# Expert phase: results copied out of PSUM and sent to DRAM one expert tile at a time instead of one quad at a time

A Trainium2 kernel in raw Bass, reviewed for correctness before it was run.

## The reference

~~~python
import numpy as np
import jax
import jax.numpy as jnp
def _softmax(x, axis=-1):
    return jax.nn.softmax(x, axis=axis)
def _gelu(x):
    return jax.nn.gelu(x, approximate=True)
def _silu(x):
    return jax.nn.silu(x)
def _sigmoid(x):
    return jax.nn.sigmoid(x)
def _layernorm(x, axis=-1, eps=1e-05):
    m = jnp.mean(x, axis=axis, keepdims=True)
    v = jnp.var(x, axis=axis, keepdims=True)
    return (x - m) / jnp.sqrt(v + eps)
def _scatter_add(tgt, idx, src, axis=0):
    return tgt.at[idx].add(src)
def _segment_sum(src, seg, n):
    return jax.ops.segment_sum(src, seg, n)
kernel_name = 'mk_adj_ffn_d1_adj_r2_2e9622'
def setup_inputs(seed: int=0):
    np.random.seed(seed)
    _w = jnp.asarray
    def _rec_inputs():
        import jax
        import jax.numpy as jnp
        _gk = jax.random.key(seed)
        x = -0.0005207 + 1.001 * jax.random.normal(jax.random.fold_in(_gk, 1), (64, 128, 128), jnp.float32)
        _w = (1.0 + jnp.arange(128, dtype=jnp.float32)) ** (-0.5)
        _w = _w / _w.mean()
        _pij = jnp.clip(0.0625 * _w[:, None] * _w[None, :], 0.0, 1.0)
        _a = jax.random.uniform(jax.random.fold_in(_gk, 2), (64, 128, 128)) < _pij
        adj = _a.astype(jnp.int32)
        return (x, adj)
    x, adj = _rec_inputs()
    def _L0_gnn_setup():
        import jax, jax.numpy as jnp
        import numpy as np
        ALPHA = 0.2
        NEG_INF = -9000000000000000.0
        key = jax.random.key(seed)
        k_h, k_adj, k_W, k_a = jax.random.split(key, 4)
        B, N, Din, Dout = (8, 512, 128, 128)
        h = jax.random.normal(k_h, (B, N, Din), dtype=jnp.float32)
        adj = jax.random.randint(k_adj, (B, N, N), 0, 2, dtype=jnp.int32)
        W = jax.random.normal(k_W, (Dout, Din), dtype=jnp.float32) * (1.0 / np.sqrt(Din))
        lim = np.float32(1.414 * np.sqrt(6.0 / (2 * Dout + 1)))
        a = jax.random.uniform(k_a, (2 * Dout, 1), dtype=jnp.float32, minval=-lim, maxval=lim)
        return {'h': h, 'adj': adj, 'W': W, 'a': a}
    _L0_gnn_all = _L0_gnn_setup()
    _L0_gnn_in = {k: v for k, v in _L0_gnn_all.items() if k in ('W', 'a')}
    del _L0_gnn_all
    def _L0_ffn_setup():
        import jax, jax.numpy as jnp
        import numpy as np
        D_MODEL = 128
        N_EXPERTS = 16
        HIDDEN = 256
        SCALE = 0.02
        key = jax.random.key(seed)
        ks = jax.random.split(key, 5)
        x = jax.random.normal(ks[0], (4, 4096, D_MODEL), dtype=jnp.float32)
        gate_w = jax.random.normal(ks[1], (D_MODEL, N_EXPERTS), dtype=jnp.float32) * SCALE
        gate_b = jnp.zeros((N_EXPERTS,), dtype=jnp.float32)
        w1 = jax.random.normal(ks[2], (N_EXPERTS, D_MODEL, HIDDEN), dtype=jnp.float32) * SCALE
        w2 = jax.random.normal(ks[3], (N_EXPERTS, D_MODEL, HIDDEN), dtype=jnp.float32) * SCALE
        w3 = jax.random.normal(ks[4], (N_EXPERTS, HIDDEN, D_MODEL), dtype=jnp.float32) * SCALE
        return {'x': x, 'gate_w': gate_w, 'gate_b': gate_b, 'w1': w1, 'w2': w2, 'w3': w3}
    _L0_ffn_all = _L0_ffn_setup()
    _L0_ffn_in = {k: v for k, v in _L0_ffn_all.items() if k in ('gate_w', 'gate_b', 'w1', 'w2', 'w3')}
    del _L0_ffn_all
    return {'x': x, 'adj': adj, 'L0_gnn_W': _L0_gnn_in['W'], 'L0_gnn_a': _L0_gnn_in['a'], 'L0_ffn_gate_w': _L0_ffn_in['gate_w'], 'L0_ffn_gate_b': _L0_ffn_in['gate_b'], 'L0_ffn_w1': _L0_ffn_in['w1'], 'L0_ffn_w2': _L0_ffn_in['w2'], 'L0_ffn_w3': _L0_ffn_in['w3']}
def reference(x, adj, L0_gnn_W, L0_gnn_a, L0_ffn_gate_w, L0_ffn_gate_b, L0_ffn_w1, L0_ffn_w2, L0_ffn_w3):
    import jax
    import jax.numpy as jnp
    def _L0_gnn_ref(h, adj, W, a):
        import jax, jax.numpy as jnp
        import numpy as np
        ALPHA = 0.2
        NEG_INF = -9000000000000000.0
        Wh = jnp.einsum('bnd,fd->bnf', h, W)
        F_ = Wh.shape[-1]
        a1 = a[:F_, 0]
        a2 = a[F_:, 0]
        src = Wh @ a1
        dst = Wh @ a2
        e = src[:, :, None] + dst[:, None, :]
        e = jnp.where(e > 0, e, ALPHA * e)
        e = jnp.where(adj > 0, e, NEG_INF)
        attention = jax.nn.softmax(e, axis=-1)
        h_prime = jnp.einsum('bij,bjf->bif', attention, Wh)
        return h_prime
    def _L0_ffn_ref(x, gate_w, gate_b, w1, w2, w3):
        import jax, jax.numpy as jnp
        import numpy as np
        D_MODEL = 128
        N_EXPERTS = 16
        HIDDEN = 256
        SCALE = 0.02
        n_experts = w1.shape[0]
        logits = jnp.einsum('bsd,de->bse', x, gate_w) + gate_b
        probs = jax.nn.softmax(logits, axis=-1)
        top_probs, top_idx = jax.lax.top_k(probs, 2)
        top_probs = top_probs / jnp.sum(top_probs, axis=-1, keepdims=True)
        dispatch = jnp.sum(jax.nn.one_hot(top_idx, n_experts, dtype=x.dtype) * top_probs[..., None], axis=-2)
        h1 = jnp.einsum('bsd,edh->bseh', x, w1)
        h2 = jnp.einsum('bsd,edh->bseh', x, w2)
        hidden = jax.nn.silu(h1) * h2
        expert_out = jnp.einsum('bseh,eho->bseo', hidden, w3)
        return jnp.einsum('bseo,bse->bso', expert_out, dispatch)
    x = x + _L0_gnn_ref(_layernorm(x, axis=-1), adj, L0_gnn_W, L0_gnn_a)
    x = x + _L0_ffn_ref(_layernorm(x, axis=-1), L0_ffn_gate_w, L0_ffn_gate_b, L0_ffn_w1, L0_ffn_w2, L0_ffn_w3)
    return x
_drawn_inputs = setup_inputs
def setup_inputs(seed=0):
    import zlib
    import numpy as np
    out = dict(_drawn_inputs(seed))
    spreads = {'L0_ffn_gate_b': (0.0, 0.8)}
    factors = {'L0_ffn_gate_w': 8.0, 'L0_ffn_w1': 8.0, 'L0_ffn_w2': 8.0, 'L0_ffn_w3': 8.0}
    for name, (base, spread) in spreads.items():
        noise = np.random.default_rng([zlib.crc32(name.encode()), seed]).standard_normal(out[name].shape)
        drawn = base * np.exp(spread * noise) if base else spread * noise
        out[name] = jnp.asarray(drawn.astype(out[name].dtype))
    for name, factor in factors.items():
        out[name] = (out[name] * factor).astype(out[name].dtype)
    return out
~~~

## The kernel before

This version passed the check below.

Parts that the change does not touch are left out, as marked.

~~~python
import concourse.bass as bass
from concourse import mybir
from contextlib import ExitStack
F32 = mybir.dt.float32
BF16 = mybir.dt.bfloat16
I32 = mybir.dt.int32
U32 = mybir.dt.uint32
ALU = mybir.AluOpType
ACT = mybir.ActivationFunctionType
AX = mybir.AxisListType
def gat_moe_kernel(nc: bass.Bass, x, adj, gnn_w, gnn_a, gate_w, gate_b, w1, w2, w3, out):
    NG, N, D = x.shape
    P = 128
    assert N == P and D == P
    GG = 4
    NI = NG // GG
    NE = gate_w.shape[1]
    HID = w1.shape[2]
    HC = HID // P
    SLOPE, EPS = 0.2, 1e-5
    MASKED = 9e15 / SLOPE
    NSEG = 2
    TS = NG // NSEG
    IS = NI // NSEG
    QT = 4
    NT = -(-(2 * TS + NE - 1) // QT) * QT
    QS = NT // QT
    NQ = NSEG * QS
    ZC = NT // IS
    assert ZC * IS == NT
    DW = D + 1
    YB = 8
    CG = TS // QT
    CB = NQ - 3 * CG // 2
    assert CB % 2 == 0 and CB < NQ - YB
    xs = [nc.dram_tensor(f"sorted_rows{s}", (NT * P, DW), F32, kind="Internal").ap() for s in range(NSEG)]
    ys = [nc.dram_tensor(f"token_rows{s}", ((NT + 2 * TS) * P, D), F32, kind="Internal").ap() for s in range(NSEG)]
    ctx = ExitStack()
    with ctx:
        def sb(name, shape, dt=F32):
            return ctx.enter_context(nc.sbuf_tensor(name, shape, dt))
        def sem(name):
            return ctx.enter_context(nc.semaphore(name))
        X = sb("X", [P, NG, D])
        H2 = sb("H2", [P, NG, DW])
        DEST = sb("DEST", [P, NQ * QT], U32)
        W12 = sb("W12", [P, NE * 2 * HID])
        W3 = sb("W3", [P, NE * HC * D])
        LG = sb("LG", [P, NG, NE])
        GATE = sb("GATE", [P, 2, NG])
        ROW = sb("ROW", [P, NSEG, 2, TS], U32)
        EID = sb("EID", [1, NSEG * NT], I32)
# ... lines 53 to 87 left out
        TE = TS * NE
# ... lines 89 to 115 left out
        bank = [ctx.enter_context(nc.psum_tensor(f"bank{i}", [P, 512], F32)) for i in range(8)]
# ... lines 117 to 145 left out
        yo_ready, dest_ready, dest_steps = sem("yo_ready"), sem("dest_ready"), sem("dest_steps")
        y_sent = [sem(f"y_sent{i}") for i in range(YB)]
        y_in = [sem(f"y_in{i}") for i in range(4)]
        part_ready, res_ready = sem("part_ready"), sem("res_ready")
        out_stored = [sem(f"out_stored{i}") for i in range(4)]
        block = ctx.enter_context(nc.Block())
        def later(n, least):
            return not isinstance(n, int) or n >= least
        def phases(eng, iteration, route):
            def peeled(i):
# ... lines 156 to 171 left out
        def experts(engine, q):
            _, values = nc.values_load_multi_w_load_instructions(
                EID[0:1, bass.ds(q * QT, QT)], engines=(engine,), min_val=0, max_val=NE - 1,
                skip_runtime_bounds_check_because="a count over NE - 1 experts")
            return list(values)
        def group_beside(q):
            n = q - CB
            return 2 * (n // 3) + n % 3 if n >= 0 and n % 3 < 2 else None
        x_v = x.rearrange("g n d -> n g d")
        adj_v = adj.rearrange("g n m -> n g m")
        out_v = out.rearrange("g n d -> n g d")
        @block.sync
        def _(sp):
            def load_group(i, par):
                if later(i, 2):
                    sp.wait_ge(mask_ready, i - 1)
                    sp.wait_ge(bn1, i - 1)
                sp.dma_start(X[:, bass.ds(i * GG, GG), :], x_v[:, bass.ds(i * GG, GG), :]).then_inc(loaded[par], 16)
                sp.dma_start(adj_t[:, par, :].rearrange("p (g m) -> p g m", g=GG),
                             adj_v[:, bass.ds(i * GG, GG), :]).then_inc(loaded[par], 16)
            def zero_rows(s, c):
                sp.dma_start(xs[s][bass.ds(c * ZC * P, ZC * P), :].rearrange("(t p) n -> p t n", p=P), zeros[:]).then_inc(zeroed[s], 16)
            def keep(k, par):
                sp.wait_ge(h2_ready, k + 1)
                sp.dma_start(H2[:, bass.ds(k * GG, GG), 0:D],
                             h2[:, par, :].rearrange("p (g d) -> p g d", d=D)).then_inc(h2_kept[par], 16)
            w12 = W12[:].rearrange("p (e k h) -> p e k h", e=NE, k=2)
            def load_expert(e):
                for k, w in enumerate((w1, w2)):
                    sp.dma_start(w12[:, bass.ds(e, 1), k, :],
                                 w[bass.ds(e, 1), :, :].rearrange("e d h -> d e h")).then_inc(weights_in, 16)
                sp.dma_start(W3[:, bass.ds(e * (HC * D), HC * D)].rearrange("p (c o) -> p c o", c=HC),
                             w3[bass.ds(e, 1), :, :].rearrange("e (c p) o -> p (e c) o", p=P)).then_inc(weights_in, 16)
            load_group(0, 0)
            sp.dma_start(Wg[:], gnn_w).then_inc(small_in, 16)
# ... lines 207 to 237 left out
            def load_quad(s, n, par):
                if later(n, 2):
                    sp.wait_ge(xs_turned, n - 1)
                    sp.wait_ge(dest_ready, n - 1)
                if later(n, 1):
                    sp.wait_ge(xs_in, 16 * n)
                sp.dma_start(xs_t[:, par, :, :],
                             xs[s][bass.ds((n - s * QS) * QT * P, QT * P), :].rearrange("(t p) n -> p t n", p=P))\
                  .then_inc(xs_in, 16)
            def load_results(s, j, b, after=None):
                if after is not None:
                    sp.wait_ge(res_ready, after + 1)
                sp.dma_start(got[b].rearrange("p k c d -> p k (c d)"),
                             ys[s][bass.ds((j - s * CG) * (QT * 2 * P) + NT * P, QT * 2 * P), :]
                             .rearrange("(k p c) d -> p k (c d)", p=P, c=2)).then_inc(y_in[b], 16)
            def store_group(j, b):
                sp.wait_ge(res_ready, j + 1)
                sp.dma_start(out_v[:, bass.ds(j * QT, QT), :], res[b]).then_inc(out_stored[b], 16)
            def results_there(s):
                for b in range(YB):
                    sp.wait_ge(y_sent[b], 16 * QT * len(range(b, QS * (s + 1), YB)))
            def load_up(q, after_third=None):
                for k, e in enumerate(experts(mybir.EngineType.SP, q)):
                    if later(q, 1):
                        sp.wait_ge(up_done, q * QT + k - (QT - 1))
                    sp.dma_start(w_t[:, k, :], W12[:, bass.ds(e * (2 * HID), 2 * HID)]).then_inc(w_in[k], 16)
                    if k == 2 and after_third is not None:
                        after_third()
            def loads(n, s, par, after_third=None):
                load_quad(s, n + 2, par)
                load_up(n + 1, after_third)
# ... lines 269 to 273 left out
            load_quad(0, 1, 1)
            with sp.Fori(0, (QS - 2) // 2) as r:
                n = r * 2
                loads(n, 0, 0)
                loads(n + 1, 0, 1)
            sp.wait_ge(eid_ready, NSEG)
            sp.wait_ge(scattered[1], 16 * 2 * TS)
            with sp.Fori(0, (CB - (QS - 2)) // 2) as r:
                n = r * 2 + (QS - 2)
                loads(n, 1, 0)
                loads(n + 1, 1, 1)
            results_there(0)
            for b in range(2):
                load_results(0, b, b)
            for n in range(CB, NQ - 1):
                j = group_beside(n - 1)
                store = None if j is None else lambda: store_group(j, j % 2)
                if n < NQ - 2:
                    loads(n, 1, n % 2, store)
                else:
                    load_up(n + 1, store)
                if j is not None and j + 2 < CG:
                    load_results(0, j + 2, j % 2, after=j)
            store_group(CG - 1, 1)
# ... lines 298 to 307 left out
            for b in range(4):
                sp.wait_ge(out_stored[b], 16 * ((CG // 2 if b < 2 else 0) + CG // 4))
        @block.tensor
        def _(pe):
# ... lines 312 to 323 left out
            def iteration(i, par, has=lambda k: True):
                if has(2):
                    j = i - 2
                    if later(j, 1):
                        pe.wait_ge(probT_ready, j)
                    pe.wait_ge(exp_done, (j + 1) * GG)
                    turn(TP, lambda g: prob[:, par, g * N:(g + 1) * N], prob_turned)
                if has(4):
                    k = i - 4
                    pe.wait_ge(h2T_ready, k + 1)
                    if later(k, 1):
                        pe.wait_ge(logits_ready, k)
                    for g in range(GG):
# ... lines 337 to 339 left out
                if has(2):
                    pe.wait_ge(probT_ready, j + 1)
                    pe.wait_ge(wh_ready, j + 1)
                    if later(j, 1):
                        pe.wait_ge(x2_ready, j)
                    for g in range(GG):
# ... lines 346 to 348 left out
                if has(0):
                    pe.wait_ge(h_ready, i + 1)
                    if later(i, 1):
                        pe.wait_ge(hT_ready, i)
                    turn(TH, lambda g: h[:, par, g * D:(g + 1) * D], h_turned)
                if has(3):
                    k = i - 3
                    pe.wait_ge(h2_ready, k + 1)
                    if later(k, 1):
                        pe.wait_ge(h2T_ready, k)
                    turn(TH2, lambda g: h2[:, 1 - par, g * D:(g + 1) * D], h2_turned)
                if has(0):
                    pe.wait_ge(hT_ready, i + 1)
                    if later(i, 1):
                        pe.wait_ge(em_ready, i)
                    nc.tensor.matmul(E[:], dst_w[:], hT[:, par, :], start=True, stop=False)
                    for g in range(GG):
                        ins = nc.tensor.matmul(E[:, g * N:(g + 1) * N], hT[:, par, g * N:(g + 1) * N], src_w[:],
                                               start=False, stop=(g == GG - 1))
                    ins.then_inc(e_done, 1)
                    if later(i, 1):
                        pe.wait_ge(wh_ready, i)
                    for g in range(GG):
                        ins = nc.tensor.matmul(WH[:, g * D:(g + 1) * D], hT[:, par, g * N:(g + 1) * N], WgT[:],
                                               start=True, stop=True)
                    ins.then_inc(wh_done, 1)
            def route(s):
                pe.wait_ge(r_chosen, s + 1)
                tab = chosen[:].rearrange("p (t e) -> p t e", e=NE)
                for e in range(NE):
                    ins = nc.tensor.matmul(LO[0:TS, 64 + e:65 + e], tab[:, :, e], ones_bf[:, 0:1], start=True, stop=True)
                ins.then_inc(r_counted, 1)
                pe.wait_ge(r_cnt, 2 * s + 1)
                nc.tensor.matmul(LO[:, 128:128 + NE], ones_bf[0:TS, :], cnt[:], start=True, stop=True).then_inc(r_total, 1)
                pe.wait_ge(r_cnt, 2 * s + 2)
                nc.tensor.matmul(RT[:, 0:TE], before_bf[:], chosen[:], start=True, stop=False)
                nc.tensor.matmul(RT[:, 0:TE], ones_bf[0:TS, :], cnt_b[:], start=False, stop=True).then_inc(r_pos, 1)
                pe.wait_ge(r_read, s + 1)
            phases(pe, iteration, route)
            XP, H, O = bank[0], bank[1:5], bank[5:7]
            pe.wait_ge(weights_in, 48 * NE)
            pe.wait_ge(eid_ready, NSEG)
            pe.wait_ge(rows_ready, 2 * NSEG)
            def turn_rows(q, par):
                pe.wait_ge(xs_in, 16 * (q + 1))
                if later(q, 1):
                    pe.wait_ge(xT_ready, q)
                turn(XP, lambda k: xs_t[:, par, k, 0:D], xs_turned)
            def up(q, par, k):
                pe.wait_ge(w_in[k], 16 * (q + 1))
                if k == 0:
                    pe.wait_ge(xT_ready, q + 1)
                if later(q, 1):
                    pe.wait_ge(hid_ready, q * QT + k - (QT - 1))
                for m in range(2 * HC):
                    ins = nc.tensor.matmul(H[k][:, m * P:(m + 1) * P], w_t[:, k, m * P:(m + 1) * P],
                                           xT[:, par, k * P:(k + 1) * P], start=True, stop=True)
                ins.then_inc(up_done, 1)
            def down(q, par, k, e):
                pe.wait_ge(hid_ready, q * QT + k + 1)
                if k == 0 and later(q, 2):
                    pe.wait_ge(yo_ready, q - 1)
                for c in range(HC):
                    ins = nc.tensor.matmul(O[par][:, k * D:(k + 1) * D], hidT[:, k, c * P:(c + 1) * P],
                                           W3[:, bass.ds(e * (HC * D) + c * D, D)], start=(c == 0), stop=(c == HC - 1))
                ins.then_inc(down_done, 1)
            def quad(q, par, e_last, e, last=False):
                for k in range(QT):
                    up(q, par, k)
                    if k == 1 and not last:
                        turn_rows(q + 1, 1 - par)
                    if k >= 2:
                        down(q, par, k - 2, e[k - 2])
                    elif e_last is not None:
                        down(q - 1, 1 - par, k + 2, e_last[k + 2])
            def load_experts(q):
                return experts(mybir.EngineType.PE, q)
            turn_rows(0, 0)
            e = [load_experts(q) for q in range(3)]
            quad(0, 0, None, e[0])
            quad(1, 1, e[0], e[1])
            quad(2, 0, e[1], e[2])
            with pe.Fori(0, (NQ - 1 - 3) // 2) as r:
                q = r * 2 + 3
                e = [load_experts(q - 1), load_experts(q)]
                quad(q, 1, e[0], e[1])
                quad(q + 1, 0, e[1], load_experts(q + 1))
            e = [load_experts(NQ - 2), load_experts(NQ - 1)]
            quad(NQ - 1, 1, e[0], e[1], last=True)
            for k in (2, 3):
                down(NQ - 1, 1, k, e[1][k])
        @block.scalar
        def _(act):
            TH, TP, TH2, E, WH, HP, LO, RT = bank
            def iteration(i, par, has=lambda k: True):
                if has(2):
                    j = i - 2
                    act.wait_ge(prob_turned, j + 1)
                    if later(j, 1):
                        act.wait_ge(att_done, j)
                    nc.scalar.activation(probT[:], TP[:], ACT.Copy).then_inc(probT_ready, 1)
                if has(3):
                    k = i - 3
                    act.wait_ge(shift_ready, k + 1)
                    if later(k, 2):
                        act.wait_ge(h2_turned, k - 1)
                        act.wait_ge(h2_kept[1 - par], k // 2 * 16 if isinstance(k, int) else (k - (1 - par)) * 8)
                    for g in range(GG):
                        ins = nc.scalar.activation(h2[:, 1 - par, g * D:(g + 1) * D],
                                                   X[:, bass.ds(k * GG + g, 1), :].rearrange("p a d -> p (a d)"), ACT.Identity,
                                                   bias=shift[:, 1 - par, g:g + 1],
                                                   scale=rstd[:, 1 - par, GG + g:GG + g + 1])
                    ins.then_inc(h2_ready, 1)
                if has(0):
                    act.wait_ge(h_turned, i + 1)
                    if later(i, 2):
                        act.wait_ge(wh_done, i - 1)
                    nc.scalar.activation(hT[:, par, :], TH[:], ACT.Copy).then_inc(hT_ready, 1)
                    act.wait_ge(loaded[par], 32 * (i // 2) + 32 if isinstance(i, int) else (i - par) * 16 + 32)
                    if later(i, 2):
                        act.wait_ge(em_ready, i - 1)
                    nc.scalar.activation(mask[:, par, :], adj_t[:, par, :], ACT.Relu, scale=2 * MASKED).then_inc(mask_ready, 1)
                if has(3):
                    act.wait_ge(h2_turned, k + 1)
                    if later(k, 1):
                        act.wait_ge(logits_done, k)
                    nc.scalar.activation(h2T[:], TH2[:], ACT.Copy).then_inc(h2T_ready, 1)
                if has(1):
                    j = i - 1
                    act.wait_ge(max_ready, j + 1)
                    if later(j, 2):
                        act.wait_ge(prob_turned, j - 1)
                        act.wait_ge(inv_ready, j - 1)
                    for g in range(GG):
                        nc.scalar.activation(prob[:, 1 - par, g * N:(g + 1) * N], lr[:, 1 - par, g * N:(g + 1) * N], ACT.Exp,
                                             bias=neg_max[:, 1 - par, g:g + 1],
                                             accum_out=row_sum[:, 1 - par, g:g + 1]).then_inc(exp_done, 1)
                if has(0):
                    act.wait_ge(wh_done, i + 1)
                    if later(i, 2):
                        act.wait_ge(att_done, i - 1)
                    nc.scalar.activation(Wh[:, par, :], WH[:], ACT.Copy).then_inc(wh_ready, 1)
            def route(s):
                act.wait_ge(r_diff, s + 1)
                nc.scalar.activation(r_e[:, 1, :], r_e[:, 0, :], ACT.Exp).then_inc(r_exp, 1)
            phases(act, iteration, route)
            XP, H, O = bank[0], bank[1:5], bank[5:7]
            def copy_rows(q, par):
                act.wait_ge(xs_turned, q + 1)
                if later(q, 2):
                    act.wait_ge(up_done, (q - 1) * QT)
                nc.scalar.activation(xT[:, par, :], XP[:], ACT.Copy).then_inc(xT_ready, 1)
            def silu(t, k):
                act.wait_ge(up_done, t + 1)
                if later(t, 2):
                    act.wait_ge(hid_ready, t - 1)
                nc.scalar.activation(sil[:, k % 2, :], H[k][:, 0:HC * P], ACT.Silu).then_inc(silu_ready, 1)
            def copy_out(q, slot):
                act.wait_ge(down_done, (q + 1) * QT)
                if later(q, YB):
                    act.wait_ge(y_sent[slot], (q - slot) * (16 * QT) // YB)
                nc.scalar.activation(yo[:, slot, :], O[slot % 2][:], ACT.Copy).then_inc(yo_ready, 1)
            def quad(q, par, slot_last):
                for k in range(QT):
                    silu(q * QT + k, k)
                    if k == 1 and later(NQ - 2, q if isinstance(q, int) else 0):
                        copy_rows(q + 1, 1 - par)
                    if k == 2 and slot_last is not None:
                        copy_out(q - 1, slot_last)
            copy_rows(0, 0)
            for q in range(YB + 1):
                quad(q, q % 2, (q - 1) % YB if q > 0 else None)
            rounds = (NQ - 1 - (YB + 1)) // YB
            with act.Fori(0, rounds) as r:
                q = r * YB + (YB + 1)
                for k in range(YB):
                    quad(q + k, (k + 1) % 2, k)
            for q in range(YB + 1 + rounds * YB, NQ):
                quad(q, q % 2, (q - 1) % YB)
            copy_out(NQ - 1, (NQ - 1) % YB)
        @block.vector
        def _(dve):
            TH, TP, TH2, E, WH, HP, LO, RT = bank
            V = nc.vector
            def carry():
                dve.wait_ge(const_steps, 10)
            def row(t, i, g):
                return t[:, bass.ds(i * GG + g, 1), :].rearrange("p a d -> p (a d)")
            def stats_of(i, batch_par, col, bn):
                for g in range(GG):
                    ins = V.bn_stats(stats[:, batch_par, col + g, :], row(X, i, g))
                ins.then_inc(bn, 1)
            def aggregate(batch_par, col, ag):
                for g in range(GG):
                    V.bn_aggr(mv[:, batch_par, col + g, :], stats[:, batch_par, col + g, :]).then_inc(ag, 1)
            def normalize(i, dst, col, batch_par):
                for g in range(GG):
                    ins = V.tensor_scalar(dst(g), row(X, i, g), mv[:, batch_par, col + g, 0:1],
                                          rstd[:, batch_par, col + g:col + g + 1], ALU.subtract, ALU.mult)
                return ins
            def add_eps(i, batch_par, col, ag, var):
                dve.wait_ge(ag, (i + 1) * GG)
                V.tensor_scalar(var_eps[:, batch_par, col:col + GG], mv[:, batch_par, col:col + GG, 1], EPS, None, ALU.add)\
                    .then_inc(var, 1)
            def first_stats(i, par):
                dve.wait_ge(loaded[par], 32 * (i // 2) + 32 if isinstance(i, int) else (i - par) * 16 + 32)
                return i
            def iteration(i, par, has=lambda k: True):
                if has(1):
                    dve.wait_ge(e_done, i)
                    dve.wait_ge(mask_ready, i)
                    if later(i, 2):
                        dve.wait_ge(lr_ready, i - 1)
                    V.scalar_tensor_tensor(em[:], mask[:, 1 - par, :], -MASKED, E[:], ALU.add, ALU.min).then_inc(em_ready, 1)
                if has(0):
                    dve.wait_ge(rstd1_ready, i + 1)
                    if later(i, 2):
                        dve.wait_ge(h_turned, i - 1)
                    normalize(i, lambda g: h[:, par, g * D:(g + 1) * D], 0, 1 - par).then_inc(h_ready, 1)
                if has(1):
                    dve.wait_ge(em_ready, i)
                    if later(i, 3):
                        dve.wait_ge(exp_done, (i - 2) * GG)
                    V.scalar_tensor_tensor(lr[:, 1 - par, :], em[:], SLOPE, em[:], ALU.mult, ALU.max).then_inc(lr_ready, 1)
# ... lines 573 to 607 left out
                if has(4):
                    k = i - 4
                    dve.wait_ge(logits_done, k + 1)
                    V.tensor_tensor(LG[:, bass.ds(k * GG, GG), :], LO[:, 0:GG * NE].rearrange("p (g e) -> p g e", e=NE),
                                    gb[:].rearrange("p (o e) -> p o e", o=1).broadcast_to([P, GG, NE]), ALU.add)\
                        .then_inc(logits_ready, 1)
# ... lines 614 to 617 left out
            def link(ins):
                steps[0] += 1
                ins.then_inc(r_steps, 1)
                dve.wait_ge(r_steps, steps[0])
            def te(ap):
                return ap.rearrange("p (t e) -> p t e", e=NE)
            def route(s):
                def per_tile(ap):
                    return ap.rearrange("p (t o) -> p t o", o=1).broadcast_to([P, TS, NE])
                def per_expert(ap, n):
                    return ap.rearrange("p (o e) -> p o e", o=1).broadcast_to([P, n, NE])
                dve.wait_ge(logits_ready, (s + 1) * IS)
                logits = LG[:, s * TS:(s + 1) * TS, :]
                for c in range(2):
                    L = logits if c == 0 else te(r_l2[:])
# ... lines 633 to 650 left out
                dve.wait_ge(r_read, s + 1)
                link(V.tensor_scalar(r_cr[:], r_c[:], float(2 ** 23), None, ALU.add))
                link(V.tensor_scalar(r_t[:, 0, :], r_cr[:], float(2 ** 23), None, ALU.subtract))
                link(V.tensor_tensor(r_ee[:], e_before[:], per_expert(r_t[:, 0, :], NE), ALU.mult))
                link(V.tensor_reduce(r_t[:, 1, :], r_ee[:], AX.X, ALU.add))
                link(V.tensor_scalar(r_t[:, 3, :], r_t[:, 1, :], float(P), None, ALU.mult))
                dve.wait_ge(r_pos, s + 1)
                link(V.tensor_tensor(te(r_a[:]), te(RT[:, 0:TE]), per_expert(r_t[:, 3, :], TS), ALU.add))
# ... lines 659 to 663 left out
                dve.wait_ge(r_exp, s + 1)
                link(V.tensor_scalar(r_e[:, 2, :], r_e[:, 1, :], 1.0, None, ALU.add))
                link(V.reciprocal(gates[:, 0, :], r_e[:, 2, :]))
                link(V.tensor_tensor(gates[:, 1, :], r_e[:, 1, :], gates[:, 0, :], ALU.mult))
# ... lines 668 to 688 left out
            H = bank[1:5]
            def gate_hidden(t, k):
                dve.wait_ge(silu_ready, t + 1)
                if later(t, QT):
                    dve.wait_ge(down_done, t - (QT - 1))
                V.tensor_tensor(hidT[:, k, :], sil[:, k % 2, :], H[k][:, HC * P:2 * HC * P], ALU.mult).then_inc(hid_ready, 1)
            def keep_dest(q, par):
                dve.wait_ge(xs_in, 16 * (q + 1))
                dest = DEST[:, bass.ds(q * QT, QT)]
                V.tensor_tensor(dest, dest, xs_t[:, par, :, D].bitcast(U32), ALU.max)\
                    .then_inc(dest_ready, 1)
            def quad(q, par_next=None, middle=None):
                for k in range(QT):
                    gate_hidden(q * QT + k, k)
                    if k == 1 and middle is not None:
                        middle()
                    if k == 1 and par_next is not None:
                        keep_dest(q + 1, par_next)
            def add_first(j, b, there):
                dve.wait_ge(y_in[b], there)
                for k in range(QT):
                    ins = V.scalar_tensor_tensor(part[b][:, k, :], got[b][:, k, 0, :], GATE[:, 0, bass.ds(j * QT + k, 1)],
                                                 row(X, j, k), ALU.mult, ALU.add)
                ins.then_inc(part_ready, 1)
            def add_second(j, b, stored):
                dve.wait_ge(part_ready, j + 1)
                if stored is not None:
                    dve.wait_ge(out_stored[b], stored)
                for k in range(QT):
                    ins = V.scalar_tensor_tensor(res[b][:, k, :], got[b][:, k, 1, :], GATE[:, 1, bass.ds(j * QT + k, 1)],
                                                 part[b][:, k, :], ALU.mult, ALU.add)
                ins.then_inc(res_ready, 1)
# ... lines 721 to 723 left out
            keep_dest(0, 0)
            quad(0, 1)
            quad(1, 0)
            with dve.Fori(0, (CB - 2) // 2) as r:
                q = r * 2 + 2
                quad(q, 1)
                quad(q + 1, 0)
            for q in range(CB, NQ):
                j_last, j = group_beside(q - 1), group_beside(q)
                quad(q, 1 - q % 2 if q < NQ - 1 else None,
                     None if j_last is None else lambda: add_second(j_last, j_last % 2, 16 * (j_last // 2) if j_last >= 2 else None))
                if j is not None:
                    add_first(j, j % 2, 16 * (j // 2 + 1))
            seg0 = [16 * CG // 2 if b < 2 else 0 for b in range(4)]
            for b in range(4):
                combine(CG + b, b, seg0[b] + 16, seg0[b] or None)
            with dve.Fori(0, (CG - 4) // 4) as r:
                for b in range(4):
                    combine(r * 4 + (CG + 4 + b), b, r * 16 + (seg0[b] + 32), r * 16 + (seg0[b] + 16))
        @block.gpsimd
        def _(pool):
            g = nc.gpsimd
            g.memset(zeros[:], 0.0).then_inc(consts, 1)
            g.iota(H2[:, :, D].bitcast(I32), pattern=[[0, NSEG], [2 * P, TS]], base=NT * P, channel_multiplier=2).then_inc(dest_steps, 1)
            g.memset(half_neg[:], -0.5).then_inc(const_steps, 1)
            g.memset(ident[:], 0.0).then_inc(const_steps, 1)
            g.memset(before[:], 1.0).then_inc(const_steps, 1)
            g.memset(ones_bf[:], 1.0).then_inc(const_steps, 1)
            g.memset(e_before[:], 1.0).then_inc(const_steps, 1)
            pool.wait_ge(const_steps, 5)
            g.affine_select(out=ident[:], in_=ident[:], compare_op=ALU.not_equal, fill=1.0, base=0,
                            pattern=[[-1, P]], channel_multiplier=1).then_inc(const_steps, 1)
            g.affine_select(out=before[:], in_=before[:], compare_op=ALU.is_gt, fill=0.0, base=0,
                            pattern=[[1, P]], channel_multiplier=-1).then_inc(const_steps, 1)
            g.affine_select(out=e_before[:], in_=e_before[:], compare_op=ALU.is_gt, fill=0.0, base=0,
                            pattern=[[1, NE], [-1, NE]], channel_multiplier=0).then_inc(const_steps, 1)
            pool.wait_ge(const_steps, 8)
            g.tensor_copy(before_bf[:], before[:]).then_inc(const_steps, 1)
            g.iota(DEST[:].bitcast(I32), pattern=[[0, NSEG], [P, NT]], base=0, channel_multiplier=1)
            g.iota(e_rank[:], pattern=[[-1, NE]], base=NE, channel_multiplier=0, allow_small_or_imprecise_dtypes=True)
            g.iota(tile_no[:], pattern=[[1, NT]], base=0, channel_multiplier=0, allow_small_or_imprecise_dtypes=True).then_inc(const_steps, 1)
            def root(var, rstd_done, i, par, col, read):
                pool.wait_ge(var, i + 1)
                if i >= 2:
                    pool.wait_ge(read, i - 1)
                g.tensor_tensor(rstd[:, par, col:col + GG], var_eps[:, par, col:col + GG], half_neg[:], ALU.pow).then_inc(rstd_done, 1)
            def scatter(s, n):
                c, t = n // TS, n % TS
                if t == 0:
                    pool.wait_ge(rows_ready, 2 * s + c + 1)
                if n == TS:
                    pool.wait_ge(scattered[s], 16 * TS)
                    g.iota(H2[:, s * TS:(s + 1) * TS, D].bitcast(I32), pattern=[[2 * P, TS]], base=NT * P + 1,
                           channel_multiplier=2).then_inc(dest_steps, 1)
                    pool.wait_ge(dest_steps, 2 + s)
                pool.indirect_dma_start(xs[s], bass.IndirectOffsetOnAxis(ap=ROW[:, s, c, t:t + 1], axis=0),
                                        H2[:, s * TS + t, :], None).then_inc(scattered[s], 16)
            def send(q):
                pool.wait_ge(dest_ready, q + 1)
                pool.wait_ge(yo_ready, q + 1)
                for k in range(QT):
                    pool.indirect_dma_start(ys[q // QS], bass.IndirectOffsetOnAxis(ap=DEST[:, q * QT + k:q * QT + k + 1], axis=0),
                                            yo[:, q % YB, k * D:(k + 1) * D], None).then_inc(y_sent[q % YB], 16)
            n = 0
            for i in range(-1, NI + 2):
                if i == IS + 4:
                    pool.wait_ge(zeroed[0], 16 * IS)
                    for par in range(2):
                        pool.wait_ge(h2_kept[par], 8 * IS)
                if i >= IS + 4:
                    for _ in range(6):
                        scatter(0, n)
                        n += 1
                if i + 1 < NI:
                    root(var1_ready, rstd1_ready, i + 1, i % 2, 0, h_ready)
                if i >= 2:
                    root(var2_ready, rstd2_ready, i - 2, i % 2, GG, h2_ready)
            for m in range(n, 2 * TS):
                scatter(0, m)
            pool.wait_ge(zeroed[1], 16 * IS)
            for par in range(2):
                pool.wait_ge(h2_kept[par], 8 * NI)
            AHEAD, EACH = 26, 5
            n = 0
            for q in range(NQ):
                for _ in range(AHEAD if q == 0 else EACH):
                    if n < 2 * TS:
                        scatter(1, n)
                        n += 1
                send(q)
_INS = ['x', 'adj', 'L0_gnn_W', 'L0_gnn_a', 'L0_ffn_gate_w', 'L0_ffn_gate_b', 'L0_ffn_w1', 'L0_ffn_w2', 'L0_ffn_w3']
_OUTS = [((64, 128, 128), 'float32')]
def kernel(**inputs):
    import numpy as _np
    import concourse.bacc as _bacc
    from concourse import mybir as _mybir
    from concourse.bass_utils import run_bass_kernel_spmd as _run
    nc = _bacc.Bacc("TRN2", target_bir_lowering=False, num_devices=1)
    arrays, args = {}, []
    for name in _INS:
        a = _np.ascontiguousarray(inputs[name])
        arrays[f"in_{name}_dram"] = a
        args.append(nc.dram_tensor(f"in_{name}_dram", a.shape, _mybir.dt.from_np(a.dtype), kind="ExternalInput").ap())
    for i, (shape, dtype) in enumerate(_OUTS):
        dt = _mybir.dt.from_np(_np.dtype(dtype))
        args.append(nc.dram_tensor(f"out_{i}_dram", shape, dt, kind="ExternalOutput").ap())
    gat_moe_kernel(nc, *args)
    r = _run(nc, [arrays], core_ids=[0])
    return r.results[0]["out_0_dram"]
~~~

## The change

The change evacuates the down-projection result of each of the four tiles in a quad as soon as that tile's matmuls finish, where the earlier version waited for the whole quad. ScalarE spreads four [128, 128] copies over the `silu` steps, and GpSimd issues each scattered store after its own copy. `yo_ready` now counts tiles, so every wait on it is rescaled, and the remaining segment-1 scatters are interleaved between the finer sends. The aim is to shorten the latency from matmul to store and to smooth the load on ScalarE and the GpSimd queue.

~~~diff
--- before.py
+++ after.py
@@ -406,9 +406,9 @@
                 ins.then_inc(up_done, 1)
             def down(q, par, k, e):
                 pe.wait_ge(hid_ready, q * QT + k + 1)
                 if k == 0 and later(q, 2):
-                    pe.wait_ge(yo_ready, q - 1)
+                    pe.wait_ge(yo_ready, (q - 1) * QT)
                 for c in range(HC):
                     ins = nc.tensor.matmul(O[par][:, k * D:(k + 1) * D], hidT[:, k, c * P:(c + 1) * P],
                                            W3[:, bass.ds(e * (HC * D) + c * D, D)], start=(c == 0), stop=(c == HC - 1))
                 ins.then_inc(down_done, 1)
@@ -502,31 +502,35 @@
                 act.wait_ge(up_done, t + 1)
                 if later(t, 2):
                     act.wait_ge(hid_ready, t - 1)
                 nc.scalar.activation(sil[:, k % 2, :], H[k][:, 0:HC * P], ACT.Silu).then_inc(silu_ready, 1)
-            def copy_out(q, slot):
-                act.wait_ge(down_done, (q + 1) * QT)
-                if later(q, YB):
+            def copy_out(q, k, slot):
+                act.wait_ge(down_done, q * QT + k + 1)
+                if k == 0 and later(q, YB):
                     act.wait_ge(y_sent[slot], (q - slot) * (16 * QT) // YB)
-                nc.scalar.activation(yo[:, slot, :], O[slot % 2][:], ACT.Copy).then_inc(yo_ready, 1)
-            def quad(q, par, slot_last):
+                nc.scalar.activation(yo[:, slot, k * D:(k + 1) * D], O[slot % 2][:, k * D:(k + 1) * D], ACT.Copy)\
+                  .then_inc(yo_ready, 1)
+            def quad(q, par, slot, first=False):
                 for k in range(QT):
                     silu(q * QT + k, k)
                     if k == 1 and later(NQ - 2, q if isinstance(q, int) else 0):
                         copy_rows(q + 1, 1 - par)
-                    if k == 2 and slot_last is not None:
-                        copy_out(q - 1, slot_last)
+                    if k == QT - 1:
+                        copy_out(q, 0, slot)
+                    elif not first:
+                        copy_out(q - 1, k + 1, (slot - 1) % YB)
             copy_rows(0, 0)
             for q in range(YB + 1):
-                quad(q, q % 2, (q - 1) % YB if q > 0 else None)
+                quad(q, q % 2, q % YB, first=q == 0)
             rounds = (NQ - 1 - (YB + 1)) // YB
             with act.Fori(0, rounds) as r:
                 q = r * YB + (YB + 1)
                 for k in range(YB):
-                    quad(q + k, (k + 1) % 2, k)
+                    quad(q + k, (k + 1) % 2, (k + 1) % YB)
             for q in range(YB + 1 + rounds * YB, NQ):
-                quad(q, q % 2, (q - 1) % YB)
-            copy_out(NQ - 1, (NQ - 1) % YB)
+                quad(q, q % 2, q % YB)
+            for k in range(1, QT):
+                copy_out(NQ - 1, k, (NQ - 1) % YB)
         @block.vector
         def _(dve):
             TH, TP, TH2, E, WH, HP, LO, RT = bank
             V = nc.vector
@@ -777,14 +781,14 @@
                            channel_multiplier=2).then_inc(dest_steps, 1)
                     pool.wait_ge(dest_steps, 2 + s)
                 pool.indirect_dma_start(xs[s], bass.IndirectOffsetOnAxis(ap=ROW[:, s, c, t:t + 1], axis=0),
                                         H2[:, s * TS + t, :], None).then_inc(scattered[s], 16)
-            def send(q):
-                pool.wait_ge(dest_ready, q + 1)
-                pool.wait_ge(yo_ready, q + 1)
-                for k in range(QT):
-                    pool.indirect_dma_start(ys[q // QS], bass.IndirectOffsetOnAxis(ap=DEST[:, q * QT + k:q * QT + k + 1], axis=0),
-                                            yo[:, q % YB, k * D:(k + 1) * D], None).then_inc(y_sent[q % YB], 16)
+            def send(q, k):
+                if k == 0:
+                    pool.wait_ge(dest_ready, q + 1)
+                pool.wait_ge(yo_ready, q * QT + k + 1)
+                pool.indirect_dma_start(ys[q // QS], bass.IndirectOffsetOnAxis(ap=DEST[:, q * QT + k:q * QT + k + 1], axis=0),
+                                        yo[:, q % YB, k * D:(k + 1) * D], None).then_inc(y_sent[q % YB], 16)
             n = 0
             for i in range(-1, NI + 2):
                 if i == IS + 4:
                     pool.wait_ge(zeroed[0], 16 * IS)
@@ -802,16 +806,17 @@
                 scatter(0, m)
             pool.wait_ge(zeroed[1], 16 * IS)
             for par in range(2):
                 pool.wait_ge(h2_kept[par], 8 * NI)
-            AHEAD, EACH = 26, 5
+            AHEAD = 26
             n = 0
             for q in range(NQ):
-                for _ in range(AHEAD if q == 0 else EACH):
-                    if n < 2 * TS:
-                        scatter(1, n)
-                        n += 1
-                send(q)
+                for k in range(QT):
+                    for _ in range(AHEAD if q == 0 and k == 0 else 2 if k == 0 else 1):
+                        if n < 2 * TS:
+                            scatter(1, n)
+                            n += 1
+                    send(q, k)
 _INS = ['x', 'adj', 'L0_gnn_W', 'L0_gnn_a', 'L0_ffn_gate_w', 'L0_ffn_gate_b', 'L0_ffn_w1', 'L0_ffn_w2', 'L0_ffn_w3']
 _OUTS = [((64, 128, 128), 'float32')]
 def kernel(**inputs):
     import numpy as _np
~~~

## The check

The check is the build for the chip, then a run in the instruction-level simulator with its race detector on. The run must end, and the outputs must be finite and agree with the reference within bounds. The ways it can end:

A. it passes
B. a data race: two accesses to the same memory (SBUF, PSUM or DRAM) that nothing orders, a PSUM bank conflict among them
C. a semaphore race: a wait that different increments can meet, or an increment or clear that is not ordered with a wait and can change what the wait sees
D. deadlock or hang: instructions wait on each other for ever, whether the build finds the cycle, the simulator stops, or the run times out
E. NaN or inf turns up in an output or on the way
F. wrong values: finite, but they differ from the reference by more than the check allows
G. a read of memory that was never written or still holds another tile's data, or an access out of bounds
H. the build refuses the kernel: no space, an operand or instruction that the hardware rules do not allow, or a check of the builder such as low-precision accumulation
I. the chip stops the program with an error

## The review, before the run

Sizes: NQ = 40, QT = 4, YB = 8, QS = 20, TS = 32. `O` is `bank[5:7]`. Each entry is one [128, 512] fp32 tensor, exactly one 2 KiB PSUM bank, holding all four tiles of a quad.

**PSUM bank of O (least trusted).** Previously ACT read `O[slot % 2][:]` after `down_done >= (q + 1) * QT`, so PE had finished with the bank. PE re-entered it only after `yo_ready`. The two engines were never in it together.

Now `copy_out(q, k, slot)` waits for `down_done >= q * QT + k + 1` and reads columns `k*D:(k+1)*D`. PE is free to run `down(q, k+1)` into the next columns of the same bank.
- PE order in quad q: `down(q,0)`, `up(q,3)`, `down(q,1)`, then in quad q+1 `up(q+1,0)`, `down(q,2)`, and so on.
- ACT order: `silu(q,3)`, `copy_out(q,0)`, `silu(q+1,0)`, `copy_out(q,1)`.

For q = 0, ACT's first copy has seen `up_done >= 4` and `down_done >= 1`; both are met before `down(0,1)` starts. `down(0,1)` waits only for `hid_ready >= 2`. Its `yo_ready` wait is guarded by `k == 0 and later(q, 2)`. Nothing orders ACT's read of bank 5 columns 0:128 against PE's write of columns 128:256.

The same holds for `copy_out(q,1)` against `down(q,2)` and `copy_out(q,2)` against `down(q,3)`, in every quad. Only `copy_out(q,3)` is clear.

The columns are disjoint, so no element is torn. However, the Trainium skill's PSUM page says a PE write and a ScalarE read in one bank and quadrant at the same time collide, even on disjoint columns. Both accesses cover all 128 partitions.

The earlier code respects this elsewhere. `pe.wait_ge(r_read, s + 1)` ends `route`, although the visible `LO` column ranges for logits and routing do not overlap. That wait makes sense as bank exclusion.

**PSUM reuse across quads.** `down(q,0)` waits for `yo_ready >= (q - 1) * QT`, which is every copy of quads 0..q-2. This is correct for two alternating banks.

**Accumulation bits.** `start=(c == 0)` clears bits over the bank, but the earlier columns are finished groups and their data stays. Safe.

**yo slots.** `copy_out(q,0)` waits for `y_sent[slot] >= (q - slot) * 64 // 8`, which is 64 per earlier quad in that slot. For q = 8, slot 0, this is 64. Copies k = 1..3 follow it in ACT order. Sends read disjoint quarters. Safe.

**Trip counts.** ACT covers q = 0..8, then 3 rounds of 8 (9..32), then 33..39, then tail copies 1..3 of quad 39: 160 increments in order. In the loop, slot `(k + 1) % YB` equals q mod 8, including the wrap at k = 7. `send` waits for `q * QT + k + 1`, up to 160. All match.

**Deadlock.** ACT's `copy_out(q-1,1)` needs `down(q-1,1)`, at the end of PE's quad q-1. `copy_out(q-1,2)` needs `down(q-1,2)`, before `up(q,1)`. `copy_out(q-1,3)` needs `down(q-1,3)`, before `up(q,2)`. `copy_out(q,0)` needs `down(q,0)`, before `up(q,3)`. Each producer precedes the `up` that the preceding `silu` consumes. PE's `yo_ready` wait refers to copies in ACT's quad q-1. No cycle.

**GpSimd.** Scatters number 26 + 3 in quad 0, then 5 per quad, reaching 64 in quad 7. SP needs them only before loading segment 1. The `n == TS` wait concerns earlier DMAs only.

**Semaphore ambiguity.** `results_there(0)` expects 192 for slots 0..3 and 128 for 4..7. A later send in a slot follows its `copy_out(q,0)`, which has waited for those same totals. Safe.

**Numerics and shapes.** The same Copy runs on quarter slices; values and layout are unchanged.

Chances: A 0.17, B 0.74, C 0.01, D 0.03, E 0.01, F 0.01, G 0.01, H 0.01, I 0.01.
Forecast: B

## The result

The version failed with a data race.

~~~text
PsumBankConflict: PSUM bank conflict (core 0): Activation READ(bank5) and the earlier PE WRITE(bank5) both use PSUM bank 5, partitions 0-31, and nothing orders them: the earlier instruction is PE instruction #539 and engine Activation is only synchronized with PE instructions through #531. Two engines may not access one 2048-byte PSUM bank within the same 32-partition quadrant at the same time, reads included and whether or not their bytes overlap (here partitions 0-127 on PE and 0-127 on Activation): the bank is one single-ported RAM per partition and the hardware does not arbitrate. On trn2 the NEFF runs to completion and NRT reports TRAINIUM_NC_ERROR_TYPE_PSUM_COLLISION (NRT_EXEC_COMPLETED_WITH_ERR, code 1004), a colliding read can return corrupted data and a colliding Activation or DVE write is mostly dropped; measured for every pairing of a PE write, an Activation read or write and a DVE read or write in one block, clean across quadrants and across banks. Order the two with a semaphore wait, or put them on different banks. (neuron-cc's scheduler fences such pairs, in a pass concourse does not run; Tile serializes the accesses to each PSUM bank.)
Prior Instruction I-2032 :  PE Matmult out=[dt.float32@bank5_set+256:[[512, 128], [1, 128]]] in=[dt.float32@W3_set:R[PE_tmp_2030][[4096, 128], [1, 128]], dt.float32@prob_set+640:[[1024, 128], [1, 128]]] start_tensor_calc=False stop_tensor_calc=True tile_size=(128, 128) tile_position=(0, 0)  update:S[down_done]++1
Current Instruction I-3065 : ACT Activation wait:S[down_done]>=1 out=[dt.float32@shared_set:[[4096, 128], [1, 128]]] in=[dt.float32@bank5_set:[[512, 128], [1, 128]], 0, 1, 0] func=ActivationFunctionType.Copy  update:S[yo_ready]++1
~~~

## The repair

A later version passed the same check. Against the failing version:

~~~diff
--- before.py
+++ after.py
@@ -401,19 +401,19 @@
                 if later(q, 1):
                     pe.wait_ge(hid_ready, q * QT + k - (QT - 1))
                 for m in range(2 * HC):
                     ins = nc.tensor.matmul(H[k][:, m * P:(m + 1) * P], w_t[:, k, m * P:(m + 1) * P],
                                            xT[:, par, k * P:(k + 1) * P], start=True, stop=True)
                 ins.then_inc(up_done, 1)
             def down(q, par, k, e):
                 pe.wait_ge(hid_ready, q * QT + k + 1)
                 if k == 0 and later(q, 2):
-                    pe.wait_ge(yo_ready, (q - 1) * QT)
+                    pe.wait_ge(yo_ready, q - 1)
                 for c in range(HC):
                     ins = nc.tensor.matmul(O[par][:, k * D:(k + 1) * D], hidT[:, k, c * P:(c + 1) * P],
                                            W3[:, bass.ds(e * (HC * D) + c * D, D)], start=(c == 0), stop=(c == HC - 1))
                 ins.then_inc(down_done, 1)
             def quad(q, par, e_last, e, last=False):
                 for k in range(QT):
                     up(q, par, k)
                     if k == 1 and not last:
                         turn_rows(q + 1, 1 - par)
@@ -497,45 +497,41 @@
                 act.wait_ge(xs_turned, q + 1)
                 if later(q, 2):
                     act.wait_ge(up_done, (q - 1) * QT)
                 nc.scalar.activation(xT[:, par, :], XP[:], ACT.Copy).then_inc(xT_ready, 1)
             def silu(t, k):
                 act.wait_ge(up_done, t + 1)
                 if later(t, 2):
                     act.wait_ge(hid_ready, t - 1)
                 nc.scalar.activation(sil[:, k % 2, :], H[k][:, 0:HC * P], ACT.Silu).then_inc(silu_ready, 1)
-            def copy_out(q, k, slot):
-                act.wait_ge(down_done, q * QT + k + 1)
-                if k == 0 and later(q, YB):
+            def copy_out(q, slot):
+                act.wait_ge(down_done, (q + 1) * QT)
+                if later(q, YB):
                     act.wait_ge(y_sent[slot], (q - slot) * (16 * QT) // YB)
-                nc.scalar.activation(yo[:, slot, k * D:(k + 1) * D], O[slot % 2][:, k * D:(k + 1) * D], ACT.Copy)\
-                  .then_inc(yo_ready, 1)
-            def quad(q, par, slot, first=False):
+                nc.scalar.activation(yo[:, slot, :], O[slot % 2][:], ACT.Copy).then_inc(yo_ready, 1)
+            def quad(q, par, slot_last):
                 for k in range(QT):
                     silu(q * QT + k, k)
                     if k == 1 and later(NQ - 2, q if isinstance(q, int) else 0):
                         copy_rows(q + 1, 1 - par)
-                    if k == QT - 1:
-                        copy_out(q, 0, slot)
-                    elif not first:
-                        copy_out(q - 1, k + 1, (slot - 1) % YB)
+                    if k == 2 and slot_last is not None:
+                        copy_out(q - 1, slot_last)
             copy_rows(0, 0)
             for q in range(YB + 1):
-                quad(q, q % 2, q % YB, first=q == 0)
+                quad(q, q % 2, (q - 1) % YB if q > 0 else None)
             rounds = (NQ - 1 - (YB + 1)) // YB
             with act.Fori(0, rounds) as r:
                 q = r * YB + (YB + 1)
                 for k in range(YB):
-                    quad(q + k, (k + 1) % 2, (k + 1) % YB)
+                    quad(q + k, (k + 1) % 2, k)
             for q in range(YB + 1 + rounds * YB, NQ):
-                quad(q, q % 2, q % YB)
-            for k in range(1, QT):
-                copy_out(NQ - 1, k, (NQ - 1) % YB)
+                quad(q, q % 2, (q - 1) % YB)
+            copy_out(NQ - 1, (NQ - 1) % YB)
         @block.vector
         def _(dve):
             TH, TP, TH2, E, WH, HP, LO, RT = bank
             V = nc.vector
             def carry():
                 dve.wait_ge(const_steps, 10)
             def row(t, i, g):
                 return t[:, bass.ds(i * GG + g, 1), :].rearrange("p a d -> p (a d)")
             def stats_of(i, batch_par, col, bn):
@@ -779,19 +775,21 @@
                     pool.wait_ge(scattered[s], 16 * TS)
                     g.iota(H2[:, s * TS:(s + 1) * TS, D].bitcast(I32), pattern=[[2 * P, TS]], base=NT * P + 1,
                            channel_multiplier=2).then_inc(dest_steps, 1)
                     pool.wait_ge(dest_steps, 2 + s)
                 pool.indirect_dma_start(xs[s], bass.IndirectOffsetOnAxis(ap=ROW[:, s, c, t:t + 1], axis=0),
                                         H2[:, s * TS + t, :], None).then_inc(scattered[s], 16)
             def send(q, k):
                 if k == 0:
                     pool.wait_ge(dest_ready, q + 1)
-                pool.wait_ge(yo_ready, q * QT + k + 1)
+                    pool.wait_ge(yo_ready, q + 1)
+                if q < NQ - 1:
+                    pool.wait_ge(hid_ready, (q + 1) * QT + k + 1)
                 pool.indirect_dma_start(ys[q // QS], bass.IndirectOffsetOnAxis(ap=DEST[:, q * QT + k:q * QT + k + 1], axis=0),
                                         yo[:, q % YB, k * D:(k + 1) * D], None).then_inc(y_sent[q % YB], 16)
             n = 0
             for i in range(-1, NI + 2):
                 if i == IS + 4:
                     pool.wait_ge(zeroed[0], 16 * IS)
                     for par in range(2):
                         pool.wait_ge(h2_kept[par], 8 * IS)
                 if i >= IS + 4:
~~~

## Which parts matter

Each of these was run through the same check:

- only the part of the repair at lines 410 to 410 (from `pe.wait_ge(yo_ready, (q - 1) * QT)`) of the failing version: failed with a data race, as before
- only the part of the repair at lines 788 to 788 (from `pool.wait_ge(yo_ready, q * QT + k + 1)`) of the failing version: failed with a data race, as before
- the repair without its part at lines 410 to 410 (from `pe.wait_ge(yo_ready, (q - 1) * QT)`) of the failing version: deadlocked ("DeadlockException: Deadlock detected! / simulate(): machine quiescent with 5 timeline(s) still parked — deadlock: /   core 0 I-3096: parked on SemWait { wait: SyncWait { sync_type: semaphore, id: 158, ant_name: Some("up_done"), wait_mode: sem_ge_imm, wait_value: Some(12), wait_reg: None }, receive_overhead_ns: 4 }")
- the repair without its part at lines 788 to 788 (from `pool.wait_ge(yo_ready, q * QT + k + 1)`) of the failing version: deadlocked ("DeadlockException: Deadlock detected! / simulate(): machine quiescent with 6 timeline(s) still parked — deadlock: /   core 0 I-3307: parked on SemWait { wait: SyncWait { sync_type: semaphore, id: 171, ant_name: Some("y_sent2"), wait_mode: sem_ge_reg, wait_value: None, wait_reg: Some("Activation_tmp_3238") }, receive_overhead_ns: 8 }")

## Why

**The fault.** `O` is `bank[5:7]`, and one bank holds the four tiles of a quad side by side. The change lets ACT read tile k once `act.wait_ge(down_done, q * QT + k + 1)` is met. PE may then already be writing tile k + 1 or a later tile into the same bank. The only PE wait on `yo_ready`, which counts ACT's copies, is guarded by `if k == 0 and later(q, 2)`. It protects the bank between quads and does nothing between the tiles of one quad.

**The reported pair.** ACT's wait `S[down_done]>=1` fits only q = 0, k = 0, so the reader is `copy_out(0, 0, 0)`. The PE write is at `bank5_set+256` with `start_tensor_calc=False stop_tensor_calc=True`, which is tile k = 2, c = 1. Its quad must be 0, because `down(2, ...)` cannot start on bank 5 before `yo_ready` reaches 4.

PE's code order is `up(0,3)`, `down(0,1)`, `up(1,0)`, `down(0,2)`. ACT has waited for `up_done >= 4` in `silu(3, 3)`, so it knows PE through the last matmul of `up(0,3)`. After that come 2 + 4 + 2 = 8 matmuls up to the second one of `down(0,2)`. The message gives #531 and #539, a difference of 8, which fits if waits are not numbered. Everything those matmuls wait for is done before ACT's copy or does not depend on it, so PE can run that far ahead.

**What removes it.** The ACT part of the repair does. `act.wait_ge(down_done, (q + 1) * QT)` followed by one copy of `O[slot % 2][:]` means PE has finished all four tiles before ACT enters the bank. In the other direction, `down(q, 0)` waits for the copies of quads 0 to q - 2 before it writes that bank again. This is real ordering on both sides, so it cures the fault. The repair's line 410 alone and its line 788 alone both left the race as before. The ACT part alone was not run.

**What must go with it.** ACT now increments `yo_ready` once per quad, so both waits on it must return to quad units.
- Without line 410, PE in code order runs `up(2,2)`, then `down(2,0)`, then `up(2,3)`. `down(2,0)` waits for `yo_ready >= 4`. ACT runs `copy_out(1, ...)`, bringing the count to 2, and then `silu(11, 3)`. That waits for `up_done >= 12`, which `up(2,3)` would give. The message shows this value, 12.
- Without line 788, `send(2, 2)` on GpSimd waits for `yo_ready >= 11`, ahead of `send(2, 3)`. ACT has copied quads 0 to 9, so the count is 10. `copy_out(10, 2)` waits for `y_sent[2] >= 64`, but only two sends of that slot went out, giving 32. ACT waits for the two missing sends, and they wait for ACT's next increment. The message names `y_sent2`.

Neither wait caused the race. Both are matching arithmetic.

**What is unrelated.** The new `pool.wait_ge(hid_ready, (q + 1) * QT + k + 1)` paces the sends and orders nothing about bank 5. The version before the change passed without it. The repair with only that wait removed was not run. The finer interleaving of `scatter` with `send(q, k)` survives in the repaired version and is harmless.

**Not settled.** The message names one conflict. The same gap exists by reading in later quads and in bank 6, but no run shows it.

## On a chip

Yes, wherever the two accesses overlap in time. The Trainium skill's PSUM page reports that a TensorE write and a ScalarE read in one bank and quadrant collide even on disjoint columns: the run ends with status 1004 and the read mostly returns wrong data. How often this kernel's copies and matmuls would overlap on a chip is not shown.

## The review in hindsight

The forecast and the cause were right. The deciding step was to treat the bank, and not the columns, as the thing to be ordered: "Nothing orders ACT's read of bank 5 columns 0:128 against PE's write of columns 128:256." The review had first listed exactly what ACT had seen, `up_done >= 4` and `down_done >= 1`, and noted that both are met before `down(0,1)` starts. It had also noted that the `yo_ready` wait is skipped for k > 0.

One gap is small. The review listed each copy only against the next tile, for example `copy_out(q,1)` against `down(q,2)`. The reported conflict is `copy_out(0,0)` against `down(0,2)`, two tiles on. A copy is open to every later tile of its quad that PE can reach before a wait that needs that copy or later ACT work, so the exposed window is wider than the review stated.

The counts it called safe, such as 160 increments of `yo_ready` and the slot arithmetic for `y_sent`, are not contradicted by any run.

## What to carry to other kernels

When a PSUM evacuation is split into smaller pieces, check whether the pieces share a 2 KiB bank and the same partitions with matmuls still to come. Disjoint columns do not help: the producer must be out of the bank before the reader enters and must stay out until the reader has finished, or the pieces must lie in different banks or quadrants. When a semaphore changes its unit, list every wait on it and convert them together, because in both runs here a wait left counting tiles, while ACT counted quads, deadlocked; a wait left with too low a count would instead pass early.
